# A change to a kernel

A Trainium2 kernel in Tile. Each change is traced through the code before it is run; then its result is given, and at the end why.

## The inputs

From the reference program:

~~~python
kernel_name = 'mk_metaformer_d2_conv_nhwc384_6d6eed'
~~~

The reference program's inputs, by name, type and shape:

~~~text
x: float32 [4, 32, 32, 384]
L0_conv_qkv_w: float32 [1152, 384]
L0_conv_gp_w: float32 [48, 384]
L0_conv_proj_w: float32 [384, 384]
L0_ffn_gate_w: float32 [384, 4]
L0_ffn_gate_b: float32 [4]
L0_ffn_w1: float32 [4, 384, 1536]
L0_ffn_b1: float32 [4, 1536]
L0_ffn_w2: float32 [4, 1536, 384]
L0_ffn_b2: float32 [4, 384]
L1_conv_Wv: float32 [384, 384]
L1_conv_Wa: float32 [972, 384]
L1_conv_Wo: float32 [384, 384]
L1_ffn_c_fc_1: float32 [1536, 32]
L1_ffn_c_fc_2: float32 [1, 12]
L1_ffn_c_proj_1: float32 [32, 1536]
L1_ffn_c_proj_2: float32 [12, 1]
~~~

## The kernel

This version passes the check below. Parts that the changes do not touch are left out, as marked.

~~~python
from contextlib import ExitStack
import concourse.bass as bass
import concourse.tile as tile
from concourse import mybir
from concourse.masks import make_identity
from concourse._compat import with_exitstack
FP = mybir.dt.float32
AF = mybir.ActivationFunctionType
ALU = mybir.AluOpType
AX = mybir.AxisListType
PSUM = bass.MemoryType.PSUM
P = 128
B, IMG, C = 4, 32, 384
NTOK = IMG * IMG
NB = NTOK // P
NT = B * NB
KC = C // P
NH, HD = 12, 32
NG, TOPK = 48, 96
GW = 4 * NG
NE, HID = 4, 1536
NF = HID // P
TAKEN = -3.0e38
QK_SCALE = HD ** -0.5
class Net:
    def __init__(self, tc, cpool, small):
        self.tc, self.nc, self.cpool, self.small = tc, tc.nc, cpool, small
        nc = self.nc
        self.xs = [cpool.tile([P, NB, C], FP, name=f"x_{b}", tag=f"x_{b}") for b in range(B)]
        self.ident = cpool.tile([P, P], FP, name="ident", tag="ident")
        make_identity(nc, self.ident)
        self.eps = {}
        for key, v in (("c", 1e-6), ("t", 1e-5)):
            e = cpool.tile([P, 1], FP, name=f"eps_{key}", tag=f"eps_{key}")
            nc.gpsimd.memset(e, v)
            self.eps[key] = e
    def x(self, i):
        return self.xs[i // NB][:, i % NB, :]
    def ln_stats(self, tiles, key):
        nc, n = self.nc, len(tiles)
        mv = self.small.tile([P, NT, 2], FP, name="ln_mv", tag="ln_mv")
        rs = self.small.tile([P, NT], FP, name="ln_rs", tag="ln_rs")
        for t, i in enumerate(tiles):
            st = self.small.tile([P, 6], FP, name="ln_st", tag="ln_st", bufs=4)
            nc.vector.bn_stats(st, self.x(i))
            nc.vector.bn_aggr(mv[:, t, :], st)
        nc.scalar.activation(rs[:, :n], mv[:, :n, 1], AF.Sqrt, bias=self.eps[key])
        nc.vector.reciprocal(rs[:, :n], rs[:, :n])
        return mv, rs
    def ln_apply(self, xn, i, t, mv, rs):
        self.nc.vector.tensor_scalar(
            xn, self.x(i), mv[:, t, 0:1], rs[:, t : t + 1], ALU.subtract, ALU.mult
        )
    def transposed(self, pool, tag, xn, out, copy):
        ps = pool.tile([P, 512], FP, name="ps_tr", tag=tag)
        for c in range(KC):
            self.nc.tensor.transpose(ps[:, c * P : (c + 1) * P], xn[:, c * P : (c + 1) * P], self.ident)
        copy(out, ps[:, :C].rearrange("p (c t) -> p c t", c=KC))
def attention(net, qkv_wT, gpT, proj_wT):
    tc, nc = net.tc, net.nc
    AHEAD = 6
    with ExitStack() as ctx:
        const = ctx.enter_context(tc.tile_pool(name="at_const", bufs=1))
        big = ctx.enter_context(tc.tile_pool(name="at_big", bufs=1))
        work = ctx.enter_context(tc.tile_pool(name="at_work", bufs=2))
        ep = ctx.enter_context(tc.tile_pool(name="at_e", bufs=NB + AHEAD))
        pp = ctx.enter_context(tc.tile_pool(name="at_p", bufs=4))
        tiny = ctx.enter_context(tc.tile_pool(name="at_tiny", bufs=6))
        ps_s = ctx.enter_context(tc.tile_pool(name="at_ps_s", bufs=2, space=PSUM))
        ps_t = ctx.enter_context(tc.tile_pool(name="at_ps_t", bufs=3, space=PSUM))
        ps_o = ctx.enter_context(tc.tile_pool(name="at_ps_o", bufs=1, space=PSUM))
        wqkv = const.tile([P, KC, 3 * C], FP, name="wqkv")
        nc.scalar.dma_start(out=wqkv, in_=qkv_wT.rearrange("(k p) o -> p k o", p=P))
        gpbd = const.tile([P, KC, GW], FP, name="gpbd")
        nc.gpsimd.memset(gpbd, 0.0)
        for j in range(4):
            nc.scalar.dma_start(
# ... lines 78 to 80 left out
        wproj = const.tile([P, KC, C], FP, name="wproj")
        nc.scalar.dma_start(out=wproj, in_=proj_wT.rearrange("(k p) o -> p k o", p=P))
        ones = const.tile([P, P], FP, name="ones")
        nc.gpsimd.memset(ones, 1.0)
        first = const.tile([P, NH, NG], FP, name="first")
# ... lines 86 to 89 left out
        hsel = const.tile([2 * NG, 2], FP, name="hsel")
# ... lines 91 to 99 left out
        qmbd = const.tile([P, KC, GW], FP, name="qmbd")
        nc.gpsimd.memset(qmbd, 0.0)
        def linear(ps, lhsT, rhs):
            for k in range(KC):
                nc.tensor.matmul(ps, lhsT=lhsT(k), rhs=rhs(k), start=k == 0, stop=k == KC - 1)
        for b in range(B):
            tiles = list(range(b * NB, (b + 1) * NB))
            mv, rs = net.ln_stats(tiles, "c")
            xnT = big.tile([P, KC, NTOK], FP, name="xnT", tag="xnT")
            for t, i in enumerate(tiles):
                xn = work.tile([P, C], FP, name="xn", tag="xn")
                net.ln_apply(xn, i, t, mv, rs)
                net.transposed(ps_t, "pt", xn, xnT[:, :, t * P : (t + 1) * P], nc.scalar.copy)
            qT = big.tile([P, KC, NTOK], FP, name="qT", tag="qT")
            kT = big.tile([P, KC, NTOK], FP, name="kT", tag="kT")
            v = big.tile([P, NB, C], FP, name="v", tag="v")
            for half in range(2):
                cols = slice(half * 512, half * 512 + 512)
                for c in range(KC):
                    for out, base, copy in ((qT, 0, nc.scalar.copy), (kT, C, nc.vector.tensor_copy)):
                        ps = ps_t.tile([P, 512], FP, name="ps_qk", tag="pt")
# ... lines 121 to 124 left out
            for t in range(NB):
                tok = slice(t * P, (t + 1) * P)
                gw = ep.tile([P, 1024], FP, name="gw", tag="e")
# ... lines 128 to 130 left out
                ):
                    ps = ps_t.tile([P, 512], FP, name="ps_qv", tag="pt")
# ... lines 133 to 135 left out
                gs = ps_s.tile([P, 1024], FP, name="gs", tag="s")
# ... lines 137 to 144 left out
                mx = tiny.tile([P, KC, 4], FP, name="g_max", tag="g_max")
# ... lines 146 to 159 left out
            for c in range(KC):
                cols = slice(c * GW, (c + 1) * GW)
                qs = ps_s.tile([P, 1024], FP, name="qsum", tag="s")
# ... lines 163 to 172 left out
                rc = tiny.tile([P, GW], FP, name="rcount", tag="rcount", bufs=1)
# ... lines 174 to 178 left out
            col = tiny.tile([P, NB, NH], FP, name="col", tag="col", bufs=2)
            def topk(t):
                c, r = t // 2, (t % 2) * 2 * NG
                ps = ps_s.tile([P, 1024], FP, name="ps_qm", tag="s")
# ... lines 183 to 188 left out
                given = work.tile([2 * NG, NTOK], FP, name="tk_given", tag="tk_given", bufs=1)
                left = work.tile([2 * NG, NTOK], FP, name="tk_left", tag="tk_left", bufs=1)
                nc.vector.tensor_scalar(given, ps[: 2 * NG, :], 0.0, None, ALU.add)
                yield
                for n in range(TOPK // 8):
                    src = given if n == 0 else left
                    m8 = tiny.tile([2 * NG, 8], FP, name="tk_max", tag="tk_max")
# ... lines 196 to 199 left out
                cp = ps_t.tile([P, 512], FP, name="ps_col", tag="pt")
# ... lines 201 to 208 left out
            def softmax(h, es):
                c, rows = h // 4, slice(32 * (h % 4), 32 * (h % 4) + 32)
                for n in range(NB):
                    ps = ps_s.tile([P, 1024], FP, name="ps_s", tag="s")
# ... lines 213 to 218 left out
                    nmx = tiny.tile([P, 1], FP, name="nmx", tag="nmx")
                    nc.vector.tensor_reduce(nmx, ps, AX.X, ALU.max, negate=True)
                    bias = tiny.tile([P, 1], FP, name="bias", tag="bias")
                    nc.vector.tensor_scalar(bias, nmx, QK_SCALE, None, ALU.mult)
                    e = ep.tile([P, 1024], FP, name="e", tag="e")
                    z = tiny.tile([P, 1], FP, name="z", tag="z")
                    nc.scalar.activation(e, ps, AF.Exp, bias=bias, scale=QK_SCALE, accum_out=z)
                    rz = tiny.tile([P, 1], FP, name="rz", tag="rz")
# ... lines 227 to 230 left out
            def values(h, es, oT, steps, ahead):
                c, j = h // 4, h % 4
                po = ps_o.tile([P, 512], FP, name="ps_o", tag="o")
                def weigh(m, wv, pts):
                    for half in range(2):
                        nc.tensor.matmul(
                            po[32 * half : 32 * half + 32, :], lhsT=wv, rhs=pts[half],
                            start=m == 0, stop=m == NB - 1,
                        )
                held = None
                for m in range(NB):
                    pts = []
                    s2 = tiny.tile([P, 2], FP, name="s2", tag="s2")
                    for half in range(2):
                        ps = ps_t.tile([P, 512], FP, name="ps_p", tag="pt")
# ... lines 246 to 250 left out
                        pT = pp.tile([P, 512], FP, name="pT", tag="pT")
# ... lines 252 to 254 left out
                    d = tiny.tile([P, 1], FP, name="d", tag="d")
# ... lines 256 to 258 left out
                    wv = tiny.tile([P, HD], FP, name="wv", tag="wv")
                    nc.gpsimd.tensor_scalar(
                        wv, v[:, m, h * HD : (h + 1) * HD], d, cm, ALU.mult, ALU.mult
                    )
                    if m >= NB - AHEAD:
                        next(ahead, None)
                    if held:
                        weigh(*held)
                    held = m, wv, pts
                    next(steps, None)
                weigh(*held)
                for half, copy in enumerate((nc.scalar.copy, nc.vector.tensor_copy)):
                    copy(
                        oT[32 * j : 32 * j + 32, c, half * 512 : half * 512 + 512],
                        po[32 * half : 32 * half + 32, :],
                    )
            oT = big.tile([P, KC, NTOK], FP, name="oT", tag="xnT")
            steps = topk(0)
            es = []
            for _ in softmax(0, es):
                next(steps, None)
            for h in range(NH):
                if h % 2 == 0:
                    for _ in steps:
                        pass
                    steps = topk(h // 2 + 1) if h + 2 < NH else iter(())
                nxt = []
                ahead = softmax(h + 1, nxt) if h + 1 < NH else iter(())
                values(h, es, oT, steps, ahead)
                for _ in ahead:
                    pass
                es = nxt
            for t, i in enumerate(tiles):
                ps = ps_t.tile([P, 512], FP, name="ps_proj", tag="pt")
                linear(
                    ps[:, :C], lambda k: oT[:, k, t * P : (t + 1) * P], lambda k: wproj[:, k, :]
                )
                nc.vector.tensor_tensor(net.x(i), net.x(i), ps[:, :C], ALU.add)
def experts(net, gate_w, gate_b, w1, b1, w2, b2):
    tc, nc = net.tc, net.nc
    TB = 512
    with ExitStack() as ctx:
        const = ctx.enter_context(tc.tile_pool(name="ex_const", bufs=1))
        wp1 = ctx.enter_context(tc.tile_pool(name="ex_w1", bufs=2))
        wp2 = ctx.enter_context(tc.tile_pool(name="ex_w2", bufs=5))
        work = ctx.enter_context(tc.tile_pool(name="ex_work", bufs=2))
        hp = ctx.enter_context(tc.tile_pool(name="ex_h", bufs=14))
        ps_h = ctx.enter_context(tc.tile_pool(name="ex_ps_h", bufs=3, space=PSUM))
        ps_y = ctx.enter_context(tc.tile_pool(name="ex_ps_y", bufs=3, space=PSUM))
        ps_g = ctx.enter_context(tc.tile_pool(name="ex_ps_g", bufs=1, space=PSUM))
        def weights(e):
            a = wp1.tile([P, KC, HID], FP, name="w1", tag="w1")
            nc.sync.dma_start(out=a, in_=w1[e].rearrange("(k p) f -> p k f", p=P))
            c = []
            for n in range(3):
                t = wp2.tile([P, 4, C], FP, name="w2", tag="w2")
                nc.sync.dma_start(
                    out=t, in_=w2[e, n * 512 : (n + 1) * 512].rearrange("(k p) o -> p k o", p=P)
                )
                c.append(t)
            return a, c
        wgate = const.tile([P, KC, NE], FP, name="wgate")
        nc.scalar.dma_start(out=wgate, in_=gate_w.rearrange("(k p) e -> p k e", p=P))
        bgate = const.tile([P, NE], FP, name="bgate")
        nc.scalar.dma_start(out=bgate, in_=gate_b.partition_broadcast(P))
        b1r = const.tile([NE * NF, P], FP, name="b1r")
        nc.scalar.dma_start(out=b1r, in_=b1.rearrange("e (f p) -> (e f) p", p=P))
        bias2 = const.tile([P, NE, C], FP, name="bias2")
        nc.scalar.dma_start(out=bias2, in_=b2.partition_broadcast(P))
        ready = weights(0)
        bias1 = const.tile([P, NE * NF], FP, name="bias1")
        ps = ps_h.tile([P, 512], FP, name="ps_b1", tag="h")
        nc.tensor.transpose(ps[:, : NE * NF], b1r, net.ident[: NE * NF, : NE * NF])
        nc.vector.tensor_copy(bias1, ps[:, : NE * NF])
        mv, rs = net.ln_stats(range(NT), "t")
        xnT = const.tile([P, KC, NT * P], FP, name="xnT")
        pg = ps_g.tile([P, NT, NE], FP, name="ps_g")
        for i in range(NT):
            xn = work.tile([P, C], FP, name="xn", tag="xn")
            net.ln_apply(xn, i, i, mv, rs)
            net.transposed(
                ps_h, "h", xn, xnT[:, :, i * P : (i + 1) * P],
                nc.scalar.copy if i % 2 else nc.vector.tensor_copy,
            )
            for k in range(KC):
                nc.tensor.matmul(
                    pg[:, i, :], lhsT=xnT[:, k, i * P : (i + 1) * P], rhs=wgate[:, k, :],
                    start=k == 0, stop=k == KC - 1,
                )
        prob = const.tile([P, NT, NE], FP, name="prob")
        one = const.tile([P, NT], FP, name="one")
        wide = [P, NT, NE]
        nc.vector.tensor_tensor(prob, pg, bgate.unsqueeze(1).to_broadcast(wide), ALU.add)
        nc.vector.tensor_reduce(one, prob, AX.X, ALU.max)
        nc.vector.tensor_tensor(prob, prob, one.unsqueeze(2).to_broadcast(wide), ALU.subtract)
        nc.scalar.activation(prob, prob, AF.Exp)
        nc.vector.tensor_reduce(one, prob, AX.X, ALU.add)
        nc.vector.reciprocal(one, one)
        nc.vector.tensor_tensor(prob, prob, one.unsqueeze(2).to_broadcast(wide), ALU.mult)
        share = const.tile([P, NT, NE], FP, name="share")
        beats = const.tile([P, NT], FP, name="beats")
        better = const.tile([P, NT], FP, name="better")
        for e in range(NE):
            others = [f for f in range(NE) if f != e]
            for n, f in enumerate(others):
                nc.vector.tensor_tensor(
                    better if n == 0 else beats, prob[:, :, f], prob[:, :, e],
                    ALU.is_ge if f < e else ALU.is_gt,
                )
                if n:
                    nc.vector.tensor_tensor(better, better, beats, ALU.add)
            nc.vector.tensor_scalar(better, better, 1.5, None, ALU.is_lt)
            nc.vector.tensor_tensor(share[:, :, e], prob[:, :, e], better, ALU.mult)
        nc.vector.tensor_reduce(one, share, AX.X, ALU.add)
        nc.vector.tensor_scalar(one, one, 1e-9, None, ALU.add)
        nc.vector.reciprocal(one, one)
        nc.vector.tensor_tensor(share, share, one.unsqueeze(2).to_broadcast(wide), ALU.mult)
        for e in range(NE):
            wa, wb = ready
            for n in range(NT * P // TB):
                hs = []
                for f in range(NF):
                    ps = ps_h.tile([P, TB], FP, name="ps_h", tag="h")
                    for k in range(KC):
                        nc.tensor.matmul(
                            ps, lhsT=wa[:, k, f * P : (f + 1) * P], rhs=xnT[:, k, n * TB : (n + 1) * TB],
                            start=k == 0, stop=k == KC - 1,
                        )
                    h = hp.tile([P, TB], FP, name="h", tag="h")
                    nc.scalar.activation(h, ps, AF.Gelu, bias=bias1[:, e * NF + f : e * NF + f + 1])
                    hs.append(h)
                for t in range(TB // P):
                    i = n * (TB // P) + t
                    ps = ps_y.tile([P, C], FP, name="ps_y", tag="y")
                    for f in range(NF):
                        nc.tensor.matmul(
                            ps, lhsT=hs[f][:, t * P : (t + 1) * P], rhs=wb[f // 4][:, f % 4, :],
                            start=f == 0, stop=f == NF - 1,
                        )
                    m = share[:, i, e : e + 1]
                    nc.vector.scalar_tensor_tensor(net.x(i), bias2[:, e, :], m, net.x(i), ALU.mult, ALU.add)
                    nc.vector.scalar_tensor_tensor(net.x(i), ps, m, net.x(i), ALU.mult, ALU.add)
                if n == 0 and e + 1 < NE:
                    ready = weights(e + 1)
def outlook(net, WvT, WaT, WoT):
    tc, nc = net.tc, net.nc
    K2 = 9
    AW = K2 * K2 * NH
    HW_ = AW // 2
    ND = 25
    PAD = IMG + 4
    DCH = 10
    with ExitStack() as ctx:
        const = ctx.enter_context(tc.tile_pool(name="ol_const", bufs=1))
        big = ctx.enter_context(tc.tile_pool(name="ol_big", bufs=1))
        ap_ = ctx.enter_context(tc.tile_pool(name="ol_attn", bufs=9))
        work = ctx.enter_context(tc.tile_pool(name="ol_work", bufs=2))
        prods = ctx.enter_context(tc.tile_pool(name="ol_prod", bufs=4))
        ps_m = ctx.enter_context(tc.tile_pool(name="ol_ps_m", bufs=2, space=PSUM))
        ps_a = ctx.enter_context(tc.tile_pool(name="ol_ps_a", bufs=1, space=PSUM))
        ps_c = ctx.enter_context(tc.tile_pool(name="ol_ps_c", bufs=1, space=PSUM))
        ps_b = ctx.enter_context(tc.tile_pool(name="ol_ps_b", bufs=3, space=PSUM))
        wv = const.tile([P, KC, C], FP, name="wv")
        nc.sync.dma_start(out=wv, in_=WvT.rearrange("(k p) o -> p k o", p=P))
        wa = const.tile([P, KC, AW], FP, name="wa")
        nc.sync.dma_start(out=wa, in_=WaT.rearrange("(k p) o -> p k o", p=P))
        wo = const.tile([P, KC, C], FP, name="wo")
        nc.sync.dma_start(out=wo, in_=WoT.rearrange("(k p) o -> p k o", p=P))
        zeros = const.tile([P, ND * NH], FP, name="zeros")
        nc.gpsimd.memset(zeros, 0.0)
        shift = {}
        for dy in (-1, 0, 1):
            for dx in (-1, 0, 1):
                for s in (0,) if dy == 0 else (0, -dy):
                    m = const.tile([P, P], FP, name=f"shift_{dy}_{dx}_{s}", tag=f"shift_{dy}_{dx}_{s}")
                    nc.gpsimd.memset(m, 0.0)
                    nc.gpsimd.affine_select(
                        out=m, in_=m, compare_op=ALU.not_equal, fill=1.0,
                        base=IMG * dy + dx + P * s, pattern=[[-1, P]], channel_multiplier=1,
                    )
                    if dx:
                        edge = 0 if dx == 1 else IMG - 1
                        nc.gpsimd.memset(m.rearrange("p (r x) -> p r x", x=IMG)[:, :, edge : edge + 1], 0.0)
                    shift[dy, dx, s] = m
        spread = const.tile([DCH * NH, DCH * NH, HD], FP, name="spread")
        nc.vector.tensor_copy(
            spread,
            net.ident[: DCH * NH, : DCH * NH].unsqueeze(2).to_broadcast([DCH * NH, DCH * NH, HD]),
        )
        vpad = const.tile([P, KC, PAD, PAD], FP, name="vpad")
        nc.vector.memset(vpad, 0.0)
        mv, rs = net.ln_stats(range(NT), "c")
        for b in range(B):
            xnT = big.tile([P, KC, NTOK], FP, name="xnT", tag="xnT")
            for t in range(NB):
                i = b * NB + t
                xn = work.tile([P, C], FP, name="xn", tag="xn")
                net.ln_apply(xn, i, i, mv, rs)
                net.transposed(ps_m, "m", xn, xnT[:, :, t * P : (t + 1) * P], nc.scalar.copy)
            attn = []
            for t in range(NB):
                pa = ps_a.tile([P, 2, 512], FP, name="ps_a", tag="a")
                for hh in range(2):
                    for k in range(KC):
                        nc.tensor.matmul(
                            pa[:, hh, :HW_], lhsT=xnT[:, k, t * P : (t + 1) * P],
                            rhs=wa[:, k, hh * HW_ : (hh + 1) * HW_], start=k == 0, stop=k == KC - 1,
                        )
                a = ap_.tile([P, K2, K2, NH], FP, name="attn", tag="attn")
                for hh in range(2):
                    heads = slice(6 * hh, 6 * hh + 6)
                    mx = work.tile([P, K2, 6], FP, name="a_max", tag="a_max")
                    given = pa[:, hh, :HW_].rearrange("p (a q h) -> p a q h", a=K2, q=K2)
                    nc.vector.tensor_reduce(mx, given.rearrange("p a q h -> p a h q"), AX.X, ALU.max)
                    nc.vector.tensor_tensor(
                        a[:, :, :, heads], given,
                        mx.unsqueeze(2).to_broadcast([P, K2, K2, 6]), ALU.subtract,
                    )
                flat = a.rearrange("p a q h -> p (a q h)")
                nc.scalar.activation(flat, flat, AF.Exp, scale=QK_SCALE)
                sm = work.tile([P, K2, NH], FP, name="a_sum", tag="a_sum")
                nc.vector.tensor_reduce(sm, a.rearrange("p a q h -> p a h q"), AX.X, ALU.add)
                nc.vector.reciprocal(sm, sm)
                nc.gpsimd.tensor_tensor(a, a, sm.unsqueeze(2).to_broadcast([P, K2, K2, NH]), ALU.mult)
                attn.append(a)
            for c in range(KC):
                for half in range(2):
                    ps = ps_m.tile([P, 512], FP, name="ps_v", tag="m")
                    for k in range(KC):
                        nc.tensor.matmul(
                            ps, lhsT=wv[:, k, c * P : (c + 1) * P],
                            rhs=xnT[:, k, half * 512 : half * 512 + 512], start=k == 0, stop=k == KC - 1,
                        )
                    nc.scalar.copy(
                        vpad[:, c, 2 + 16 * half : 18 + 16 * half, 2 : 2 + IMG],
                        ps.rearrange("p (y x) -> p y x", x=IMG),
                    )
            for half in range(2):
                cos = []
                for t in range(4 * half, 4 * half + 4):
                    pc = ps_c.tile([P, 512], FP, name="ps_c", tag="c")
# ... lines 500 to 515 left out
                    co = work.tile([P, ND * NH], FP, name="co", tag="co", bufs=5)
                    nc.scalar.copy(co, pc[:, : ND * NH])
                    cos.append(co)
                coT = work.tile([DCH * NH, 3, 512], FP, name="coT", tag="coT")
                for ch in range(3):
                    n = min(DCH, ND - DCH * ch) * NH
                    ps = ps_m.tile([P, 512], FP, name="ps_ct", tag="m")
# ... lines 523 to 528 left out
                y = work.tile([P, KC, 512], FP, name="y", tag="y")
                for c in range(KC):
                    acc = y[:, c, :].rearrange("p (y x) -> p y x", x=IMG)
                    for d in range(ND):
                        ch, l = d // DCH, d % DCH
                        n = min(DCH, ND - DCH * ch) * NH
                        ps = ps_b.tile([P, 512], FP, name="ps_b", tag="b")
# ... lines 536 to 545 left out
                        pr = prods.tile([P, 512], FP, name="prod", tag="prod")
                        nc.vector.tensor_tensor(pr.rearrange("p (y x) -> p y x", x=IMG), ps3, src, ALU.mult)
                        nc.gpsimd.tensor_tensor(y[:, c, :], y[:, c, :], pr, ALU.add)
                for t in range(4):
                    i = b * NB + 4 * half + t
                    ps = ps_m.tile([P, 512], FP, name="ps_wo", tag="m")
# ... lines 552 to 557 left out
def kron_ffn(net, fc1T, fc2, proj1T, proj2, out):
    tc, nc = net.tc, net.nc
    A, K = 32, 12
    TB = 512
    with ExitStack() as ctx:
        const = ctx.enter_context(tc.tile_pool(name="kf_const", bufs=1))
        work = ctx.enter_context(tc.tile_pool(name="kf_work", bufs=3))
        hp = ctx.enter_context(tc.tile_pool(name="kf_h", bufs=4))
        ps_h = ctx.enter_context(tc.tile_pool(name="kf_ps_h", bufs=3, space=PSUM))
        ps_y = ctx.enter_context(tc.tile_pool(name="kf_ps_y", bufs=2, space=PSUM))
        ps_m = ctx.enter_context(tc.tile_pool(name="kf_ps_m", bufs=3, space=PSUM))
        wf = const.tile([A, HID], FP, name="wf")
        nc.sync.dma_start(out=wf, in_=fc1T)
        wp = const.tile([P, NF, A], FP, name="wp")
        nc.sync.dma_start(out=wp, in_=proj1T.rearrange("(f p) a -> p f a", p=P))
        f2 = const.tile([P, K], FP, name="f2")
        nc.sync.dma_start(out=f2, in_=fc2.rearrange("a b -> (a b)").partition_broadcast(P))
        p2 = const.tile([P, K], FP, name="p2")
        nc.sync.dma_start(out=p2, in_=proj2.rearrange("a b -> (a b)").partition_broadcast(P))
        wide = [P, A, K]
        mv, rs = net.ln_stats(range(NT), "t")
        for n in range(NT * P // TB):
            pt = ps_m.tile([P, 512], FP, name="ps_x", tag="m")
            for t in range(TB // P):
                i = n * (TB // P) + t
                xn = work.tile([P, C], FP, name="xn", tag="xn")
                net.ln_apply(xn, i, i, mv, rs)
                xn3 = xn.rearrange("p (a k) -> p a k", k=K)
                nc.gpsimd.tensor_tensor(xn3, xn3, f2.unsqueeze(1).to_broadcast(wide), ALU.mult)
                xr = work.tile([P, A], FP, name="xr", tag="xr")
                nc.vector.tensor_reduce(xr, xn3, AX.X, ALU.add)
                nc.tensor.transpose(pt[:A, t * P : (t + 1) * P], xr, net.ident)
            xrT = work.tile([A, TB], FP, name="xrT", tag="xrT")
            nc.vector.tensor_copy(xrT, pt[:A, :])
            py = ps_y.tile([P, TB], FP, name="ps_y", tag="y")
            for f in range(NF):
                ps = ps_h.tile([P, TB], FP, name="ps_h", tag="h")
                nc.tensor.matmul(ps, lhsT=wf[:, f * P : (f + 1) * P], rhs=xrT, start=True, stop=True)
                h = hp.tile([P, TB], FP, name="h", tag="h")
                nc.scalar.activation(h, ps, AF.Gelu)
                nc.tensor.matmul(py[:A, :], lhsT=wp[:, f, :], rhs=h, start=f == 0, stop=f == NF - 1)
            yT = work.tile([A, TB], FP, name="yT", tag="yT")
            nc.vector.tensor_copy(yT, py[:A, :])
            po = ps_m.tile([P, 512], FP, name="ps_yt", tag="m")
            for t in range(TB // P):
                i = n * (TB // P) + t
                nc.tensor.transpose(po[:, t * A : (t + 1) * A], yT[:, t * P : (t + 1) * P], net.ident[:A, :A])
                o = work.tile([P, C], FP, name="o", tag="o")
                nc.vector.tensor_tensor(
                    o.rearrange("p (a k) -> p a k", k=K),
                    po[:, t * A : (t + 1) * A].unsqueeze(2).to_broadcast(wide),
                    p2.unsqueeze(1).to_broadcast(wide), ALU.mult,
                )
                nc.gpsimd.tensor_tensor(o, o, net.x(i), ALU.add)
                nc.sync.dma_start(out=out[i * P : (i + 1) * P, :], in_=o)
@with_exitstack
def metaformer_kernel(
    ctx: ExitStack,
    tc: tile.TileContext,
    x, qkv_wT, gpT, proj_wT, gate_w, gate_b, w1, b1, w2, b2,
    WvT, WaT, WoT, fc1T, fc2, proj1T, proj2, out,
):
    cpool = ctx.enter_context(tc.tile_pool(name="cpool", bufs=1))
    small = ctx.enter_context(tc.tile_pool(name="small", bufs=2))
    net = Net(tc, cpool, small)
    for b in range(B):
        for half in range(2):
            tiles = slice(4 * half, 4 * half + 4)
            r = b * NTOK + half * 512
            tc.nc.sync.dma_start(
                out=net.xs[b][:, tiles, :], in_=x[r : r + 512, :].rearrange("(t p) c -> p t c", p=P)
            )
    attention(net, qkv_wT, gpT, proj_wT)
    experts(net, gate_w, gate_b, w1, b1, w2, b2)
    outlook(net, WvT, WaT, WoT)
    kron_ffn(net, fc1T, fc2, proj1T, proj2, out)
def laid_out(i):
    import numpy as np
    a = {k: np.asarray(v) for k, v in i.items()}
    wa = a["L1_conv_Wa"].reshape(2, 6, 9, 9, C)
    return {
        "x": a["x"].reshape(-1, C),
        "qkv_wT": a["L0_conv_qkv_w"].T,
        "gpT": a["L0_conv_gp_w"].reshape(NH, NG, HD).transpose(0, 2, 1).reshape(NH * HD, NG),
        "proj_wT": a["L0_conv_proj_w"].T,
        "gate_w": a["L0_ffn_gate_w"],
        "gate_b": a["L0_ffn_gate_b"],
        "w1": a["L0_ffn_w1"],
        "b1": a["L0_ffn_b1"],
        "w2": a["L0_ffn_w2"],
        "b2": a["L0_ffn_b2"],
        "WvT": a["L1_conv_Wv"].T,
        "WaT": wa.transpose(0, 2, 3, 1, 4).reshape(-1, C).T,
        "WoT": a["L1_conv_Wo"].T,
        "fc1T": a["L1_ffn_c_fc_1"].T,
        "fc2": a["L1_ffn_c_fc_2"],
        "proj1T": a["L1_ffn_c_proj_1"].T,
        "proj2": a["L1_ffn_c_proj_2"],
    }
def kernel(**inputs):
    import numpy as np
    import concourse.bacc as bacc
    from concourse.bass_utils import run_bass_kernel_spmd
    nc = bacc.Bacc("TRN2", target_bir_lowering=False, num_devices=1)
    arrays, args = {}, []
    for name, a in laid_out(inputs).items():
        a = np.ascontiguousarray(a)
        arrays[f"in_{name}_dram"] = a
        args.append(
            nc.dram_tensor(f"in_{name}_dram", a.shape, mybir.dt.from_np(a.dtype), kind="ExternalInput").ap()
        )
    args.append(nc.dram_tensor("out_dram", (NT * P, C), FP, kind="ExternalOutput").ap())
    with tile.TileContext(nc) as tc:
        metaformer_kernel(tc, *args)
    r = run_bass_kernel_spmd(nc, [arrays], core_ids=[0])
    return r.results[0]["out_dram"].reshape(B, IMG, IMG, C)
~~~

## The check

Each version is built for the chip and then run in the instruction-level simulator with its race detector on. The run must end, and the outputs must be finite and agree with the reference within bounds. A version can fail by a data race, a semaphore race, a deadlock, NaN or inf, wrong values, a read of memory that it has not written, or a refusal by the build. The simulator fills memory that was never written with NaN and refuses most reads of bytes that still belong to an earlier tile. Tile gives a tile its slot at its first write; tiles of one tag take their slots in the order in which the code first writes them, while other ready work may be reordered; a deadlock over slots is found when the kernel is built.

## Change 1, to the kernel above

~~~diff
--- before.py
+++ after.py
@@ -294,55 +294,63 @@
                     ps[:, :C], lambda k: oT[:, k, t * P : (t + 1) * P], lambda k: wproj[:, k, :]
                 )
                 nc.vector.tensor_tensor(net.x(i), net.x(i), ps[:, :C], ALU.add)
-def experts(net, gate_w, gate_b, w1, b1, w2, b2):
+def experts(net, gate_w, gate_b, wup, wdown):
     tc, nc = net.tc, net.nc
     TB = 512
+    TT = TB // P
+    NBLK = (2 * NT * P + NE * (TB - 1)) // TB
+    NSLOT = NBLK * TB
+    BIG = float(4 * NSLOT)
+    I32 = mybir.dt.int32
     with ExitStack() as ctx:
         const = ctx.enter_context(tc.tile_pool(name="ex_const", bufs=1))
         wp1 = ctx.enter_context(tc.tile_pool(name="ex_w1", bufs=2))
-        wp2 = ctx.enter_context(tc.tile_pool(name="ex_w2", bufs=5))
-        work = ctx.enter_context(tc.tile_pool(name="ex_work", bufs=2))
+        wp2 = ctx.enter_context(tc.tile_pool(name="ex_w2", bufs=2))
+        work = ctx.enter_context(tc.tile_pool(name="ex_work", bufs=4))
+        blk = ctx.enter_context(tc.tile_pool(name="ex_blk", bufs=2))
         hp = ctx.enter_context(tc.tile_pool(name="ex_h", bufs=14))
+        dram = ctx.enter_context(tc.tile_pool(name="ex_dram", bufs=1, space=bass.MemoryType.DRAM))
         ps_h = ctx.enter_context(tc.tile_pool(name="ex_ps_h", bufs=3, space=PSUM))
         ps_y = ctx.enter_context(tc.tile_pool(name="ex_ps_y", bufs=3, space=PSUM))
         ps_g = ctx.enter_context(tc.tile_pool(name="ex_ps_g", bufs=1, space=PSUM))
-        def weights(e):
-            a = wp1.tile([P, KC, HID], FP, name="w1", tag="w1")
-            nc.sync.dma_start(out=a, in_=w1[e].rearrange("(k p) f -> p k f", p=P))
-            c = []
-            for n in range(3):
-                t = wp2.tile([P, 4, C], FP, name="w2", tag="w2")
-                nc.sync.dma_start(
-                    out=t, in_=w2[e, n * 512 : (n + 1) * 512].rearrange("(k p) o -> p k o", p=P)
-                )
-                c.append(t)
-            return a, c
+        xg = dram.tile([NSLOT, C], FP, name="xg")
+        yg = dram.tile([NSLOT, C], FP, name="yg")
         wgate = const.tile([P, KC, NE], FP, name="wgate")
         nc.scalar.dma_start(out=wgate, in_=gate_w.rearrange("(k p) e -> p k e", p=P))
         bgate = const.tile([P, NE], FP, name="bgate")
         nc.scalar.dma_start(out=bgate, in_=gate_b.partition_broadcast(P))
-        b1r = const.tile([NE * NF, P], FP, name="b1r")
-        nc.scalar.dma_start(out=b1r, in_=b1.rearrange("e (f p) -> (e f) p", p=P))
-        bias2 = const.tile([P, NE, C], FP, name="bias2")
-        nc.scalar.dma_start(out=bias2, in_=b2.partition_broadcast(P))
-        ready = weights(0)
-        bias1 = const.tile([P, NE * NF], FP, name="bias1")
-        ps = ps_h.tile([P, 512], FP, name="ps_b1", tag="h")
-        nc.tensor.transpose(ps[:, : NE * NF], b1r, net.ident[: NE * NF, : NE * NF])
-        nc.vector.tensor_copy(bias1, ps[:, : NE * NF])
+        ones = const.tile([P, P], FP, name="ones")
+        nc.gpsimd.memset(ones, 1.0)
+        before = const.tile([P, P], FP, name="before")
+        nc.gpsimd.affine_select(
+            out=before, in_=ones, compare_op=ALU.is_ge, fill=0.0,
+            base=-1, pattern=[[1, P]], channel_multiplier=-1,
+        )
+        NSTEP = NT * P // TB
+        steps = const.tile([P, NE, NSTEP], FP, name="steps")
+        nc.gpsimd.iota(
+            steps, pattern=[[0, NE], [TB, NSTEP]], base=0, channel_multiplier=0,
+            allow_small_or_imprecise_dtypes=True,
+        )
+        number = const.tile([P, NBLK], FP, name="number")
+        nc.gpsimd.iota(
+            number, pattern=[[1, NBLK]], base=0, channel_multiplier=0,
+            allow_small_or_imprecise_dtypes=True,
+        )
+        lane = const.tile([P, 1], FP, name="lane")
+        nc.gpsimd.iota(
+            lane, pattern=[[0, 1]], base=0, channel_multiplier=1, allow_small_or_imprecise_dtypes=True,
+        )
         mv, rs = net.ln_stats(range(NT), "t")
-        xnT = const.tile([P, KC, NT * P], FP, name="xnT")
         pg = ps_g.tile([P, NT, NE], FP, name="ps_g")
         for i in range(NT):
             xn = work.tile([P, C], FP, name="xn", tag="xn")
             net.ln_apply(xn, i, i, mv, rs)
-            net.transposed(
-                ps_h, "h", xn, xnT[:, :, i * P : (i + 1) * P],
-                nc.scalar.copy if i % 2 else nc.vector.tensor_copy,
-            )
+            xnT = work.tile([P, KC, P], FP, name="xnT", tag="xnT")
+            net.transposed(ps_h, "h", xn, xnT, nc.scalar.copy if i % 2 else nc.vector.tensor_copy)
             for k in range(KC):
                 nc.tensor.matmul(
-                    pg[:, i, :], lhsT=xnT[:, k, i * P : (i + 1) * P], rhs=wgate[:, k, :],
+                    pg[:, i, :], lhsT=xnT[:, k, :], rhs=wgate[:, k, :],
                     start=k == 0, stop=k == KC - 1,
                 )
         prob = const.tile([P, NT, NE], FP, name="prob")
@@ -356,6 +364,7 @@
         nc.vector.reciprocal(one, one)
         nc.vector.tensor_tensor(prob, prob, one.unsqueeze(2).to_broadcast(wide), ALU.mult)
         share = const.tile([P, NT, NE], FP, name="share")
+        sel = const.tile([P, NT, NE], FP, name="sel")
         beats = const.tile([P, NT], FP, name="beats")
         better = const.tile([P, NT], FP, name="better")
         for e in range(NE):
@@ -367,39 +376,131 @@
                 )
                 if n:
                     nc.vector.tensor_tensor(better, better, beats, ALU.add)
-            nc.vector.tensor_scalar(better, better, 1.5, None, ALU.is_lt)
-            nc.vector.tensor_tensor(share[:, :, e], prob[:, :, e], better, ALU.mult)
+            nc.vector.tensor_scalar(sel[:, :, e], better, 1.5, None, ALU.is_lt)
+        nc.vector.tensor_tensor(share, prob, sel, ALU.mult)
         nc.vector.tensor_reduce(one, share, AX.X, ALU.add)
         nc.vector.tensor_scalar(one, one, 1e-9, None, ALU.add)
         nc.vector.reciprocal(one, one)
         nc.vector.tensor_tensor(share, share, one.unsqueeze(2).to_broadcast(wide), ALU.mult)
-        for e in range(NE):
-            wa, wb = ready
-            for n in range(NT * P // TB):
-                hs = []
+        run = [const.tile([P, NT, NE], FP, name=f"run_{n}", tag=f"run_{n}") for n in range(2)]
+        src, d = sel, 1
+        while d < NT:
+            dst = run[0] if src is not run[0] else run[1]
+            nc.vector.tensor_copy(dst[:, :d, :], src[:, :d, :])
+            nc.vector.tensor_tensor(dst[:, d:, :], src[:, d:, :], src[:, : NT - d, :], ALU.add)
+            src, d = dst, 2 * d
+        pos = src
+        count = pos[:, NT - 1, :]
+        pc = ps_h.tile([P, 512], FP, name="ps_count", tag="h")
+        nc.tensor.matmul(pc[:, :NE], lhsT=before, rhs=count, start=True, stop=True)
+        nc.tensor.matmul(pc[:, NE : 2 * NE], lhsT=ones, rhs=count, start=True, stop=True)
+        counts = const.tile([P, 2 * NE], FP, name="counts")
+        nc.vector.tensor_copy(counts, pc[:, : 2 * NE])
+        fills = const.tile([P, NE, NSTEP], FP, name="fills")
+        nc.vector.tensor_tensor(
+            fills, counts[:, NE:].unsqueeze(2).to_broadcast([P, NE, NSTEP]), steps, ALU.is_gt
+        )
+        blocks = const.tile([P, NE], FP, name="blocks")
+        nc.vector.tensor_reduce(blocks, fills, AX.X, ALU.add)
+        ends = const.tile([P, NE], FP, name="ends")
+        nc.vector.tensor_copy(ends[:, 0:1], blocks[:, 0:1])
+        for e in range(1, NE):
+            nc.vector.tensor_tensor(ends[:, e : e + 1], ends[:, e - 1 : e], blocks[:, e : e + 1], ALU.add)
+        base = const.tile([P, NE], FP, name="base")
+        nc.vector.tensor_tensor(base, ends, blocks, ALU.subtract)
+        nc.vector.tensor_scalar(base, base, float(TB), -1.0, ALU.mult, ALU.add)
+        nc.vector.tensor_tensor(base, base, counts[:, :NE], ALU.add)
+        nc.vector.tensor_tensor(pos, pos, base.unsqueeze(1).to_broadcast(wide), ALU.add)
+        past = const.tile([P, NBLK, NE - 1], FP, name="past")
+        nc.vector.tensor_tensor(
+            past, number.unsqueeze(2).to_broadcast([P, NBLK, NE - 1]),
+            ends[:, : NE - 1].unsqueeze(1).to_broadcast([P, NBLK, NE - 1]), ALU.is_ge,
+        )
+        owner = const.tile([P, NBLK], FP, name="owner")
+        nc.vector.tensor_reduce(owner, past, AX.X, ALU.add)
+        nc.vector.tensor_scalar(owner, owner, float(P), lane, ALU.mult, ALU.add)
+        rows = const.tile([P, NBLK], I32, name="rows")
+        nc.vector.tensor_copy(rows, owner)
+        part = const.tile([P, NT, NE], FP, name="part")
+        slot = [const.tile([P, NT], FP, name=f"slot_{n}", tag=f"slot_{n}") for n in range(2)]
+        weight = [const.tile([P, NT], FP, name=f"weight_{n}", tag=f"weight_{n}") for n in range(2)]
+        index = [const.tile([P, NT], I32, name=f"index_{n}", tag=f"index_{n}") for n in range(2)]
+        nc.vector.tensor_scalar(part, pos, -1.0, BIG, ALU.mult, ALU.add)
+        nc.vector.tensor_tensor(part, part, sel, ALU.mult)
+        nc.vector.tensor_reduce(slot[0], part, AX.X, ALU.max)
+        nc.vector.tensor_scalar(slot[0], slot[0], -1.0, BIG, ALU.mult, ALU.add)
+        nc.vector.tensor_tensor(part, pos, sel, ALU.mult)
+        nc.vector.tensor_reduce(slot[1], part, AX.X, ALU.max)
+        for n in range(2):
+            nc.vector.tensor_copy(index[n], slot[n])
+            nc.vector.tensor_tensor(part, pos, slot[n].unsqueeze(2).to_broadcast(wide), ALU.is_equal)
+            nc.vector.tensor_tensor(part, part, share, ALU.mult)
+            nc.vector.tensor_reduce(weight[n], part, AX.X, ALU.add)
+        sent = []
+        for i in range(NT):
+            xn = work.tile([P, C], FP, name="xs", tag="xn")
+            net.ln_apply(xn, i, i, mv, rs)
+            for n in range(2):
+                s = nc.gpsimd.indirect_dma_start(
+                    out=xg[:, :], out_offset=bass.IndirectOffsetOnAxis(ap=index[n][:, i : i + 1], axis=0),
+                    in_=xn, in_offset=None,
+                )
+                for o in sent:
+                    tc.declare_no_dep(s.ins, o, reason="slots of tokens are distinct")
+                sent.append(s.ins)
+        def weights(n):
+            up = wp1.tile([P, KC * HID + NF], FP, name="up", tag="up")
+            down = wp2.tile([P, NF * C + C], FP, name="down", tag="down")
+            for t, w in ((up, wup), (down, wdown)):
+                nc.gpsimd.indirect_dma_start(
+                    out=t, out_offset=None, in_=w,
+                    in_offset=bass.IndirectOffsetOnAxis(ap=rows[:, n : n + 1], axis=0),
+                )
+            return up, down
+        for n in range(NBLK):
+            up, down = weights(n)
+            xb = blk.tile([P, TT, C], FP, name="xb", tag="xb")
+            nc.sync.dma_start(
+                out=xb, in_=xg[n * TB : (n + 1) * TB, :].rearrange("(t p) c -> p t c", p=P)
+            )
+            xbT = blk.tile([P, KC, TB], FP, name="xbT", tag="xbT")
+            for t in range(TT):
+                net.transposed(
+                    ps_h, "h", xb[:, t, :], xbT[:, :, t * P : (t + 1) * P],
+                    nc.scalar.copy if t % 2 else nc.vector.tensor_copy,
+                )
+            hs = []
+            for f in range(NF):
+                ps = ps_h.tile([P, TB], FP, name="ps_h", tag="h")
+                for k in range(KC):
+                    o = k * HID + f * P
+                    nc.tensor.matmul(
+                        ps, lhsT=up[:, o : o + P], rhs=xbT[:, k, :], start=k == 0, stop=k == KC - 1,
+                    )
+                h = hp.tile([P, TB], FP, name="h", tag="h")
+                nc.scalar.activation(h, ps, AF.Gelu, bias=up[:, KC * HID + f : KC * HID + f + 1])
+                hs.append(h)
+            for t in range(TT):
+                ps = ps_y.tile([P, C], FP, name="ps_y", tag="y")
                 for f in range(NF):
-                    ps = ps_h.tile([P, TB], FP, name="ps_h", tag="h")
-                    for k in range(KC):
-                        nc.tensor.matmul(
-                            ps, lhsT=wa[:, k, f * P : (f + 1) * P], rhs=xnT[:, k, n * TB : (n + 1) * TB],
-                            start=k == 0, stop=k == KC - 1,
-                        )
-                    h = hp.tile([P, TB], FP, name="h", tag="h")
-                    nc.scalar.activation(h, ps, AF.Gelu, bias=bias1[:, e * NF + f : e * NF + f + 1])
-                    hs.append(h)
-                for t in range(TB // P):
-                    i = n * (TB // P) + t
-                    ps = ps_y.tile([P, C], FP, name="ps_y", tag="y")
-                    for f in range(NF):
-                        nc.tensor.matmul(
-                            ps, lhsT=hs[f][:, t * P : (t + 1) * P], rhs=wb[f // 4][:, f % 4, :],
-                            start=f == 0, stop=f == NF - 1,
-                        )
-                    m = share[:, i, e : e + 1]
-                    nc.vector.scalar_tensor_tensor(net.x(i), bias2[:, e, :], m, net.x(i), ALU.mult, ALU.add)
-                    nc.vector.scalar_tensor_tensor(net.x(i), ps, m, net.x(i), ALU.mult, ALU.add)
-                if n == 0 and e + 1 < NE:
-                    ready = weights(e + 1)
+                    nc.tensor.matmul(
+                        ps, lhsT=hs[f][:, t * P : (t + 1) * P], rhs=down[:, f * C : (f + 1) * C],
+                        start=f == 0, stop=f == NF - 1,
+                    )
+                y = work.tile([P, C], FP, name="y", tag="y")
+                nc.vector.tensor_tensor(y, ps, down[:, NF * C :], ALU.add)
+                r = n * TB + t * P
+                nc.sync.dma_start(out=yg[r : r + P, :], in_=y)
+        for i in range(NT):
+            for n in range(2):
+                y = work.tile([P, C], FP, name="yt", tag="y")
+                nc.gpsimd.indirect_dma_start(
+                    out=y, out_offset=None, in_=yg[:, :],
+                    in_offset=bass.IndirectOffsetOnAxis(ap=index[n][:, i : i + 1], axis=0),
+                )
+                nc.vector.scalar_tensor_tensor(
+                    net.x(i), y, weight[n][:, i : i + 1], net.x(i), ALU.mult, ALU.add
+                )
 def outlook(net, WvT, WaT, WoT):
     tc, nc = net.tc, net.nc
     K2 = 9
@@ -447,13 +548,13 @@
         )
         vpad = const.tile([P, KC, PAD, PAD], FP, name="vpad")
         nc.vector.memset(vpad, 0.0)
-        mv, rs = net.ln_stats(range(NT), "c")
         for b in range(B):
+            mv, rs = net.ln_stats(range(b * NB, (b + 1) * NB), "c")
             xnT = big.tile([P, KC, NTOK], FP, name="xnT", tag="xnT")
             for t in range(NB):
                 i = b * NB + t
                 xn = work.tile([P, C], FP, name="xn", tag="xn")
-                net.ln_apply(xn, i, i, mv, rs)
+                net.ln_apply(xn, i, t, mv, rs)
                 net.transposed(ps_m, "m", xn, xnT[:, :, t * P : (t + 1) * P], nc.scalar.copy)
             attn = []
             for t in range(NB):
@@ -614,7 +715,7 @@
 def metaformer_kernel(
     ctx: ExitStack,
     tc: tile.TileContext,
-    x, qkv_wT, gpT, proj_wT, gate_w, gate_b, w1, b1, w2, b2,
+    x, qkv_wT, gpT, proj_wT, gate_w, gate_b, wup, wdown,
     WvT, WaT, WoT, fc1T, fc2, proj1T, proj2, out,
 ):
     cpool = ctx.enter_context(tc.tile_pool(name="cpool", bufs=1))
@@ -628,13 +729,25 @@
                 out=net.xs[b][:, tiles, :], in_=x[r : r + 512, :].rearrange("(t p) c -> p t c", p=P)
             )
     attention(net, qkv_wT, gpT, proj_wT)
-    experts(net, gate_w, gate_b, w1, b1, w2, b2)
+    experts(net, gate_w, gate_b, wup, wdown)
     outlook(net, WvT, WaT, WoT)
     kron_ffn(net, fc1T, fc2, proj1T, proj2, out)
 def laid_out(i):
     import numpy as np
     a = {k: np.asarray(v) for k, v in i.items()}
     wa = a["L1_conv_Wa"].reshape(2, 6, 9, 9, C)
+    up = np.concatenate(
+        [
+            a["L0_ffn_w1"].reshape(NE, KC, P, HID).transpose(0, 2, 1, 3).reshape(NE, P, -1),
+            a["L0_ffn_b1"].reshape(NE, NF, P).transpose(0, 2, 1),
+        ], axis=2,
+    )
+    down = np.concatenate(
+        [
+            a["L0_ffn_w2"].reshape(NE, NF, P, C).transpose(0, 2, 1, 3).reshape(NE, P, -1),
+            np.broadcast_to(a["L0_ffn_b2"][:, None, :], (NE, P, C)),
+        ], axis=2,
+    )
     return {
         "x": a["x"].reshape(-1, C),
         "qkv_wT": a["L0_conv_qkv_w"].T,
@@ -642,10 +755,8 @@
         "proj_wT": a["L0_conv_proj_w"].T,
         "gate_w": a["L0_ffn_gate_w"],
         "gate_b": a["L0_ffn_gate_b"],
-        "w1": a["L0_ffn_w1"],
-        "b1": a["L0_ffn_b1"],
-        "w2": a["L0_ffn_w2"],
-        "b2": a["L0_ffn_b2"],
+        "wup": up.reshape(NE * P, -1),
+        "wdown": down.reshape(NE * P, -1),
         "WvT": a["L1_conv_Wv"].T,
         "WaT": wa.transpose(0, 2, 3, 1, 4).reshape(-1, C).T,
         "WoT": a["L1_conv_Wo"].T,
~~~

### Trace

1. The hunks in order.
 - `experts` header: new signature (`wup`, `wdown`), NBLK, NSLOT and BIG.
 - Pools: `ex_w2` 5 to 2, `ex_work` 2 to 4, new `ex_blk`, and new DRAM pool `ex_dram` holding `xg` and `yg`.
 - Constants: `ones`, `before`, `steps`, `number`, `lane`; the bias tiles are removed.
 - Gate loop: `xnT` becomes a rotating [P, KC, P] tile.
 - Selection: new `sel`; then prefix sums, matmul `ps_count`, block owners, `slot`, `weight`, `index`.
 - Data path: scatter into `xg`, weight gather by `rows`, block loop, store to `yg`, gather and weighted add.
 - `outlook`: LayerNorm statistics per image.
 - Host: `up` and `down` are concatenated and reshaped to 512 rows.

2. Sizes. NBLK = (2·4096 + 4·511) // 512 = 10236 // 512 = 19, so NSLOT = 9728 and BIG = 38912. Four ceilings of counts totalling 8192 come to at most 19 blocks, so every real slot lies below 9728.

3. SBUF space. Bytes per partition:
 - cpool and small: about 50,624.
 - const: about 6,400.
 - up: 2·18,496. down: 2·19,968.
 - work: three tags of 4·1,536, that is 18,432.
 - blk: 2·6,144 + 2·6,144 = 24,576.
 - hp: 14·2,048 = 28,672.

 The total is near 205,600, against about 212,992 usable (the Trainium skill's SBUF page gives 224 KiB less 16 KiB). The margin is about 7 KiB, so it fits. PSUM is 3 + 3 + 1 = 7 banks.

4. Prefix sums. Is `dst` ever the buffer being read? d=1: `sel` to run_0; d=2: run_0 to run_1; d=4: to run_0; d=8: to run_1; d=16: to run_0; then d=32 ends the loop. The two buffers always differ. `pos` is run_0, holding inclusive counts along i. `count = pos[:, NT - 1, :]` is read by both matmuls before the in-place add to `pos`, an overlap on one tile that Tile tracks.

5. Cross-partition part. `before` keeps 1 where -1 - k + m >= 0, thus k < m. As lhsT it gives the exclusive sum over lower partitions, and `ones` gives totals. The two matmuls write columns 0:4 and 4:8 of one bank, each as a complete group with its own start and stop. The second start clears bits, not data, and nothing accumulates on the first group again.

6. Blocks. `fills` compares the count with 0, 512, ..., 3584; the sum is ceil(count/512), up to 8. `base` = (ends − blocks)·512 − 1 + earlier count, so the first token of an expert gets slot start·512. `past` compares n with three ends; `owner` ranges 0 to 3 even for unused trailing blocks. `rows` is owner·128 + lane, at most 511, within the 512 rows of `wup` and `wdown`.

7. Two slots per token. `is_ge` for f < e and `is_gt` otherwise breaks ties, so exactly two entries of `sel` are 1. `slot[0]` is BIG minus the largest BIG − pos, the smaller slot; `slot[1]` is the larger. All are integers below 2^24 and exact in fp32. A coincidental match with an unselected `pos` is multiplied by `share` = 0. The weights are right.

8. Host layout. `up` row e·128+p holds w1[e, k·128+p, :] at k·HID, then b1[e, f·128+p] at 4608+f. The code reads `up[:, o : o + P]` with o = k·HID + f·P and the bias at `KC * HID + f`. `down` holds w2 at f·C and b2 at 4608:4992. Both agree.

9. Slots. `hs` holds 12 of 14 `h` tiles and is freed by the down matmuls of the same block. `up` and `down` have two slots each, released after their block. Tag `xn` (4) is freed by the transposes in the gate loop and by two scatters per tile in the scatter loop; tag `y` by the store or by the add. No tile waits on a later one of its own tag.

10. Scatter ordering. `tc.declare_no_dep(s.ins, o, ...)` removes the edges among 64 scatters. The Trainium skill's DMA page says that two DMAs are not ordered by sharing a queue, so safety rests on distinct slots, which steps 6 and 7 give. The load of `xb` overlaps all 64 declared writes. Whether the builder still makes it wait for each one, and whether the race detector uses the real indices, is not visible in the code. That stays a possibility, not a finding.

11. Who writes each row of `xg` before `xb` reads it? The only writer is `out=xg[:, :]` with the offsets in `index`: 64 scatters of 128 rows, 8192 rows. The reader is `in_=xg[n * TB : (n + 1) * TB, :]` for n = 0..18, 9728 rows. At least 1536 rows therefore have no writer. No memset or zero DMA touches `xg`.

12. Example counts 2100, 2000, 2050, 2042: blocks 5, 4, 5, 4, so ends 5, 9, 14, 18.
 - n=0 reads full rows.
 - n=4 reads rows 2048 to 2559, of which 52 are written and 460 are not.
 - n=18 reads rows 9216 to 9727, none written.

 Even if every count divided by 512, 16 blocks would be used and blocks 16 to 18 would still be unwritten. The read is certain for any input.

13. What follows from those rows? Unwritten memory is NaN, so `xb` receives NaN. `net.transposed` sends it through `nc.tensor.transpose(..., self.ident)` into PSUM and `xbT`; then the matmuls, Gelu, `y` and `yg` carry NaN.
 Could it remain in padding? Matmuls up and down keep tokens in separate columns and rows, and `yg` padding rows are never named by `index`, so those stages alone do not mix it.
 The transpose has data against an identity. If evaluated as products, NaN·0 spoils all 128 columns, the 52 real tokens of block 4 included; if it passes values through, real tokens survive. In both cases NaN is on the way through the engines.

14. Final gather. `yt` reads only slots of real tokens; each was stored by the `yg` write, and all slots are in bounds. `net.x(i)` is updated twice on VectorE, ordered through the tile.

15. `outlook`. `net.ln_stats(range(b * NB, (b + 1) * NB), "c")` fills mv entries 0..7 and `ln_apply(xn, i, t, mv, rs)` uses t. Image b is altered only by its own trip, so the statistics equal the earlier ones. This closes.

16. Weighing. The arithmetic, space and slots hold. The certain fault is the read of at least 1536 unwritten `xg` rows, met first at the earliest partial block. The load is a legal in-bounds DMA of a partly written tensor, so the likely symptom is the NaN itself in the transposes and expert matmuls rather than a refused read. The unordered scatters are a lesser, possible risk. The forecast is NaN on the way; a pass would need both pass-through transposes and no objection to NaN in padding.

Verdict before the run: it produces NaN or inf (chance of passing: 30 in 100).

### Result

The version produced NaN or inf.

~~~text
NonfiniteError: xg_17127 has 174336 nan elements, 88.671875%
~~~

## Trying a fix

Step 11 found it: nothing fills the rows of `xg` that no token takes. In the message, 174336 is 454 rows of 384, and 88.671875% makes the whole read 512 rows, one `xb` load with 58 rows written. Every row needs a finite value before the scatters.

~~~diff
--- before.py
+++ after.py
@@ -316,4 +316,10 @@
         xg = dram.tile([NSLOT, C], FP, name="xg")
         yg = dram.tile([NSLOT, C], FP, name="yg")
+        blank = blk.tile([P, TT, C], FP, name="blank", tag="xb")
+        nc.vector.memset(blank, 0.0)
+        for n in range(NBLK):
+            nc.sync.dma_start(
+                out=xg[n * TB : (n + 1) * TB, :].rearrange("(t p) c -> p t c", p=P), in_=blank
+            )
         wgate = const.tile([P, KC, NE], FP, name="wgate")
         nc.scalar.dma_start(out=wgate, in_=gate_w.rearrange("(k p) e -> p k e", p=P))
~~~

The 19 stores of 512 rows cover all 9728 rows, so padding becomes zero and stays finite through the experts. `blank` borrows an `xb` slot, adding no space, and is freed by its stores. The scatters name all of `xg` and should follow the stores. The main risk is the `declare_no_dep` calls: whether later scatters keep their order after the stores, and the loads after all 64 scatters, is not shown by the code. Chance of passing: 77 in 100.

The patched version passed the check.

The run confirms that zeros written before the scatters cure the fault, and that the kept `declare_no_dep` calls pass the race detector; the patched version was not run on a chip. The fill gives up some freedom: the scatters wait for 19 stores, which also write the 8192 rows that tokens overwrite, and `blank` holds one of the two `xb` slots meanwhile. `yg` needs no fill, since the block loop stores all its rows.

## Why change 1 failed

The rule is the check's own: memory that was never written is NaN. A load over whole blocks therefore needs a writer for every row in them, whether or not a later gather names the row. Before the change, `experts` read `xnT` and the weights directly, with no padding: each token column of `xnT` had been written from a LayerNorm tile.

On a chip (not run), padding would hold stale DRAM bytes. `index` never names a padding row, but `nc.tensor.transpose` has the data against an identity. A stale NaN could reach real tokens of a partial block if it is evaluated as products. Harm is therefore unclear.

The trace in hindsight. The forecast was right and for the right cause. Steps 11 and 12 decided it and hold.

Step 16 is false in "likely symptom is the NaN itself in the transposes and expert matmuls rather than a refused read": the message names `xg`, so the stop came at the load's source. Step 13 errs likewise in "In both cases NaN is on the way through the engines".

Step 10 left the `declare_no_dep` doubt open. The patched version keeps those lines and passes, so the race detector accepts them; that settles nothing for a chip. Step 13's question of products against pass-through stays open: the failing run stopped earlier, and the patched version has no NaN in the padding.

To carry over. When a dense computation becomes scatter, fixed blocks and gather, count the rows the scatter writes against the rows the block loads read. Under this check, padding that a load reads needs a writer even if no later gather names it.
